# Moving the scaled-adjacency path one iteration later: its PSUM bank, its place in the five engine streams, and the semaphores that order it

A Trainium2 kernel in raw Bass, reviewed for correctness before it was run.

## The reference

~~~python
import numpy as np
import jax
import jax.numpy as jnp
def _softmax(x, axis=-1):
    return jax.nn.softmax(x, axis=axis)
def _gelu(x):
    return jax.nn.gelu(x, approximate=True)
def _silu(x):
    return jax.nn.silu(x)
def _sigmoid(x):
    return jax.nn.sigmoid(x)
def _layernorm(x, axis=-1, eps=1e-05):
    m = jnp.mean(x, axis=axis, keepdims=True)
    v = jnp.var(x, axis=axis, keepdims=True)
    return (x - m) / jnp.sqrt(v + eps)
def _scatter_add(tgt, idx, src, axis=0):
    return tgt.at[idx].add(src)
def _segment_sum(src, seg, n):
    return jax.ops.segment_sum(src, seg, n)
kernel_name = 'mk_adj_resnorm_d2_adj_r2_fb0e44'
def setup_inputs(seed: int=0):
    np.random.seed(seed)
    _w = jnp.asarray
    def _rec_inputs():
        import jax
        import jax.numpy as jnp
        _gk = jax.random.key(seed)
        x = -0.0002928 + 1 * jax.random.normal(jax.random.fold_in(_gk, 1), (32, 256, 256), jnp.float32)
        _w = (1.0 + jnp.arange(256, dtype=jnp.float32)) ** (-0.5)
        _w = _w / _w.mean()
        _pij = jnp.clip(0.015625 * _w[:, None] * _w[None, :], 0.0, 1.0)
        _a = jax.random.uniform(jax.random.fold_in(_gk, 2), (32, 256, 256)) < _pij
        _a = jnp.logical_or(_a, jnp.swapaxes(_a, -1, -2))
        _a = jnp.logical_or(_a, jnp.eye(256, dtype=bool))
        _af = _a.astype(jnp.float32)
        _af = _af * jax.random.uniform(jax.random.fold_in(_gk, 3), (32, 256, 256), jnp.float32, 0.05, 1)
        adj = _af
        return (x, adj)
    x, adj = _rec_inputs()
    def _L0_gnn_setup():
        import jax, jax.numpy as jnp
        import numpy as np
        B, N, DIN, DOUT, K = (4, 1024, 256, 256, 3)
        key = jax.random.key(seed)
        ks = jax.random.split(key, 8)
        X = jax.random.normal(ks[0], (B, N, DIN), dtype=jnp.float32)
        A = jax.random.uniform(ks[1], (B, N, N), dtype=jnp.float32)
        Wv = jax.random.normal(ks[2], (DIN, DOUT), dtype=jnp.float32) * 0.02
        bv = jax.random.normal(ks[3], (DOUT,), dtype=jnp.float32) * 0.02
        aw = jax.random.normal(ks[4], (2 * DOUT, 1), dtype=jnp.float32) * 0.05
        ab = jax.random.normal(ks[5], (1,), dtype=jnp.float32) * 0.05
        Wk = jax.random.normal(ks[6], (K, DIN, DOUT), dtype=jnp.float32) * 0.02
        bk = jax.random.normal(ks[7], (K, DOUT), dtype=jnp.float32) * 0.02
        return {'X': X, 'A': A, 'Wv': Wv, 'bv': bv, 'aw': aw, 'ab': ab, 'Wk': Wk, 'bk': bk}
    _L0_gnn_all = _L0_gnn_setup()
    _L0_gnn_in = {k: v for k, v in _L0_gnn_all.items() if k in ('Wv', 'bv', 'aw', 'ab', 'Wk', 'bk')}
    del _L0_gnn_all
    def _L1_gnn_setup():
        import jax, jax.numpy as jnp
        import numpy as np
        EPS = 1e-06
        key = jax.random.key(seed)
        k1, k2, k3 = jax.random.split(key, 3)
        B, N, F, O = (8, 2048, 256, 256)
        x = jax.random.normal(k1, (B, N, F), dtype=jnp.float32)
        adj = jax.random.uniform(k2, (B, N, N), dtype=jnp.float32)
        W = jax.random.normal(k3, (O, 2 * F), dtype=jnp.float32) * (1.0 / np.sqrt(2 * F))
        return {'x': x, 'adj': adj, 'W': W}
    _L1_gnn_all = _L1_gnn_setup()
    _L1_gnn_in = {k: v for k, v in _L1_gnn_all.items() if k in ('W',)}
    del _L1_gnn_all
    return {'x': x, 'adj': adj, 'L0_gnn_Wv': _L0_gnn_in['Wv'], 'L0_gnn_bv': _L0_gnn_in['bv'], 'L0_gnn_aw': _L0_gnn_in['aw'], 'L0_gnn_ab': _L0_gnn_in['ab'], 'L0_gnn_Wk': _L0_gnn_in['Wk'], 'L0_gnn_bk': _L0_gnn_in['bk'], 'L1_gnn_W': _L1_gnn_in['W']}
def reference(x, adj, L0_gnn_Wv, L0_gnn_bv, L0_gnn_aw, L0_gnn_ab, L0_gnn_Wk, L0_gnn_bk, L1_gnn_W):
    import jax
    import jax.numpy as jnp
    def _L0_gnn_ref(X, A, Wv, bv, aw, ab, Wk, bk):
        import jax, jax.numpy as jnp
        import numpy as np
        B, N, DIN, DOUT, K = (4, 1024, 256, 256, 3)
        d = Wv.shape[1]
        Xw = X @ Wv + bv
        sj = Xw @ aw[:d, 0]
        si = Xw @ aw[d:, 0]
        e = jax.nn.leaky_relu(sj[:, None, :] + si[:, :, None] + ab[0], negative_slope=0.2)
        alpha_matrix = A * jnp.exp(e)
        transition = alpha_matrix / (jnp.sum(alpha_matrix, axis=-1, keepdims=True) + 1e-12)
        H = jnp.zeros(X.shape[:-1] + (d,), dtype=X.dtype)
        Xk = X
        for k in range(Wk.shape[0]):
            H = H + Xk @ Wk[k] + bk[k]
            Xk = jnp.einsum('bij,bjd->bid', transition, Xk)
        return jax.nn.relu(H)
    def _L1_gnn_ref(x, adj, W):
        import jax, jax.numpy as jnp
        import numpy as np
        EPS = 1e-06
        deg = jnp.sum(adj, axis=-1, keepdims=True)
        agg = jnp.einsum('bij,bjf->bif', adj, x) / jnp.maximum(deg, EPS)
        cat = jnp.concatenate([x, agg], axis=2)
        out = jnp.einsum('bnf,of->bno', cat, W)
        return jax.nn.relu(out)
    x = _layernorm(x + _L0_gnn_ref(x, adj, L0_gnn_Wv, L0_gnn_bv, L0_gnn_aw, L0_gnn_ab, L0_gnn_Wk, L0_gnn_bk), axis=-1)
    x = _layernorm(x + _L1_gnn_ref(x, adj, L1_gnn_W), axis=-1)
    return x
_drawn_inputs = setup_inputs
def setup_inputs(seed=0):
    import zlib
    import numpy as np
    out = dict(_drawn_inputs(seed))
    spreads = {}
    factors = {'L0_gnn_Wv': 3.249, 'L0_gnn_bv': 8.0, 'L0_gnn_aw': 3.373}
    for name, (base, spread) in spreads.items():
        noise = np.random.default_rng([zlib.crc32(name.encode()), seed]).standard_normal(out[name].shape)
        drawn = base * np.exp(spread * noise) if base else spread * noise
        out[name] = jnp.asarray(drawn.astype(out[name].dtype))
    for name, factor in factors.items():
        out[name] = (out[name] * factor).astype(out[name].dtype)
    return out
~~~

## The kernel before

This version passed the check below.

~~~python
import concourse.bass as bass
from concourse import mybir
from contextlib import ExitStack
def build(nc, x_in, adj_in, wv_in, bv_in, aw_in, ab_in, wk_in, bk_in, w1_in, out):
    f32, f32r = mybir.dt.float32, mybir.dt.float32r
    ALU, ACT, AX = mybir.AluOpType, mybir.ActivationFunctionType, mybir.AxisListType
    GRAPHS, N, D = x_in.shape
    P = 128
    NB = N // P
    DB = D // P
    LN_EPS, SUM_EPS, DEG_EPS, SLOPE = 1e-5, 1e-12, 1e-6, 0.2
    COLS = 4
    SJ, SI, SI_SLOPED = 0, 1, 2
    TILE = 32
    UNROLL = 2
    FIRST_LOOPED = 2
    LOOPED = (GRAPHS - 2 - FIRST_LOOPED) // UNROLL * UNROLL
    BEFORE = list(range(-2, FIRST_LOOPED))
    AFTER = list(range(FIRST_LOOPED + LOOPED, GRAPHS + 2))
    x_rows = x_in.rearrange("g (b p) d -> g p b d", p=P)
    x_tiles = x_in.rearrange("g (q a) (d c b) -> g c a d q b", a=TILE, b=TILE, c=P // TILE)
    adj_rows = adj_in.rearrange("g (b p) d -> g p b d", p=P)
    out_rows = out.rearrange("g (b p) d -> g p b d", p=P)
    def here(base, c):
        return not isinstance(base, int) or 0 <= c < GRAPHS
    def done(base, c):
        return base + (c + 1)
    def landed(base, c, transfers=1):
        return base * (8 * transfers) + 16 * transfers * (c // 2 + 1)
    ctx = ExitStack()
    with ctx:
        def sb(name, shape, dt=f32):
            return ctx.enter_context(nc.sbuf_tensor(name, shape, dt))
        def sem(name):
            return ctx.enter_context(nc.semaphore(name))
        x = sb("x", [P, 2, NB, D])
        xs = sb("xs", [P, 2, DB, N // TILE, TILE])
        xt = sb("xt", [P, DB, N])
        adj = sb("adj", [P, 2, NB, N])
        xt_hi, xt_lo = sb("xt_hi", [P, 2, DB, N], f32r), sb("xt_lo", [P, 2, DB, N], f32r)
        u_hi, u_lo = sb("u_hi", [P, 2, NB, D], f32r), sb("u_lo", [P, 2, NB, D], f32r)
        v_hi, v_lo = sb("v_hi", [P, NB, D], f32r), sb("v_lo", [P, NB, D], f32r)
        tt_hi, tt_lo = sb("tt_hi", [P, NB, N], f32r), sb("tt_lo", [P, NB, N], f32r)
        bt_hi, bt_lo = sb("bt_hi", [P, 2, NB, N], f32r), sb("bt_lo", [P, 2, NB, N], f32r)
        x1t_hi, x1t_lo = sb("x1t_hi", [P, DB, N], f32r), sb("x1t_lo", [P, DB, N], f32r)
        g_hi, g_lo = sb("g_hi", [P, NB, D], f32r), sb("g_lo", [P, NB, D], f32r)
        steep, gentle = sb("steep", [P, NB, N]), sb("gentle", [P, NB, N])
        trans = sb("trans", [P, NB, N])
        badj = sb("badj", [P, NB, N])
        y1 = sb("y1", [P, NB, D])
        x1 = sb("x1", [P, 2, NB, D])
        y2 = sb("y2", [P, NB, D])
        res = sb("res", [P, 2, NB, D])
        scores = sb("scores", [P, NB, COLS])
        row_sum, row_inv = sb("row_sum", [P, NB]), sb("row_inv", [P, NB])
        deg, deg_inv = sb("deg", [P, NB]), sb("deg_inv", [P, NB])
        deg_scratch = sb("deg_scratch", [P, NB, N])
        bn1, bn2 = sb("bn1", [P, NB, 6]), sb("bn2", [P, NB, 6])
        mv1, mv2 = sb("mv1", [P, NB, 2]), sb("mv2", [P, NB, 2])
        ln_var, ln_rstd, ln_shift = (sb(f"ln_{name}", [P, 2, NB]) for name in ("var", "rstd", "shift"))
        w2_hi, w2_lo = sb("w2_hi", [P, DB, D + COLS], f32r), sb("w2_lo", [P, DB, D + COLS], f32r)
        w10_hi, w10_lo = sb("w10_hi", [P, DB, 2 * D], f32r), sb("w10_lo", [P, DB, 2 * D], f32r)
        wax_hi, wax_lo = sb("wax_hi", [P, DB, 2 * D], f32r), sb("wax_lo", [P, DB, 2 * D], f32r)
        wk = sb("wk", [P, 3, DB, D])
        wv = sb("wv", [P, DB, D])
        wcat = sb("wcat", [P, D // P, 2 * D])
        aw = sb("aw", [P, 2, D])
        bv, ab, bk = sb("bv", [P, D]), sb("ab", [P, 1]), sb("bk", [P, 3, D])
        bias01, bias = sb("bias01", [P, D]), sb("bias", [P, D])
        w2s = sb("w2s", [P, DB, COLS])
        score_scratch = sb("score_scratch", [P, 6, D])
        const_parts, score_const = sb("const_parts", [P, 3]), sb("score_const", [P, COLS])
        minus_half, minus_one, ln_eps = sb("minus_half", [P, NB]), sb("minus_one", [P, NB]), sb("ln_eps", [P, NB])
        ident = sb("ident", [P, P])
        def bank(name, shape):
            return ctx.enter_context(nc.psum_tensor(name, shape, f32))
        u_ps = bank("u_ps", [P, 2, 512])
        vh_ps = bank("vh_ps", [P, 2, 512])
        go_ps = bank("go_ps", [P, 2, 512])
        ta_ps = bank("ta_ps", [P, 2, 256])
        tb_ps = bank("tb_ps", [P, 2, 256])
        sj_ps = u_ps[:, :, 384:512]
        v_ps, h_ps = vh_ps[:, :, 0:D], vh_ps[:, :, D:2 * D]
        g_ps, o_ps = go_ps[:, :, 0:D], go_ps[:, :, D:2 * D]
        s_x = [sem(f"s_x{i}") for i in range(2)]
        s_xs = [sem(f"s_xs{i}") for i in range(2)]
        s_adj = [sem(f"s_adj{i}") for i in range(2)]
        s_res = [sem(f"s_res{i}") for i in range(2)]
        s_wk = [sem(f"s_wk{i}") for i in range(3)]
        s_wcat, s_wv, s_const_in, s_bk = sem("s_wcat"), sem("s_wv"), sem("s_const_in"), sem("s_bk")
        s_ident0, s_ident, s_half = sem("s_ident0"), sem("s_ident"), sem("s_half")
        s_wt = sem("s_wt")
        s_whi, s_wlo = sem("s_whi"), sem("s_wlo")
        W2, W2_COLS, W1, W0, WX, WA = range(1, 7)
        s_cols, s_parts, s_const = sem("s_cols"), sem("s_parts"), sem("s_const")
        s_bias01, s_bias = sem("s_bias01"), sem("s_bias")
        p_u, p_sj, p_tt, p_bt = sem("p_u"), sem("p_sj"), sem("p_tt"), sem("p_bt")
        p_v, p_h, p_x1t, p_g, p_o = sem("p_v"), sem("p_h"), sem("p_x1t"), sem("p_g"), sem("p_o")
        a_xt, a_u, a_tt, a_bt = sem("a_xt"), sem("a_u"), sem("a_tt"), sem("a_bt")
        a_v, a_x1t, a_g, a_exp, a_deg = sem("a_v"), sem("a_x1t"), sem("a_g"), sem("a_exp"), sem("a_deg")
        v_xt = sem("v_xt")
        v_u, v_tt, v_bt = sem("v_u"), sem("v_tt"), sem("v_bt")
        v_v, v_x1t, v_g = sem("v_v"), sem("v_x1t"), sem("v_g")
        v_degc, v_deg = sem("v_degc"), sem("v_deg")
        v_alpha, v_sum, v_inv, v_exp = sem("v_alpha"), sem("v_sum"), sem("v_inv"), sem("v_exp")
        v_hb, v_y1, v_mv1 = sem("v_hb"), sem("v_y1"), sem("v_mv1")
        v_y2, v_mv2 = sem("v_y2"), sem("v_mv2")
        g_xt = sem("g_xt")
        g_t, g_badj, g_x1, g_res = sem("g_t"), sem("g_badj"), sem("g_x1"), sem("g_res")
        block = ctx.enter_context(nc.Block())
        @block.sync
        def _(sp):
            def load_x(base, c):
                if here(base, c):
                    if here(base, c - 2):
                        sp.wait_ge(v_y1, done(base, c - 2))
                    sp.dma_start(x[:, c % 2], x_rows[base + c]).then_inc(s_x[c % 2], 16)
            def load_tiles(base, c):
                if here(base, c):
                    if here(base, c - 2):
                        sp.wait_ge(v_xt, done(base, c - 2))
                    for t in range(P // TILE):
                        sp.dma_start(xs[t * TILE:(t + 1) * TILE, c % 2], x_tiles[base + c, t]).then_inc(s_xs[c % 2], 16)
            def load_adj(base, c):
                if not here(base, c):
                    return
                if here(base, c - 2):
                    sp.wait_ge(v_alpha, done(base, c - 2))
                    sp.wait_ge(g_badj, done(base, c - 2))
                sp.dma_start(adj[:, c % 2], adj_rows[base + c]).then_inc(s_adj[c % 2], 16)
            def store(base, c):
                if here(base, c):
                    sp.wait_ge(g_res, done(base, c))
                    sp.dma_start(out_rows[base + c], res[:, c % 2]).then_inc(s_res[c % 2], 16)
            def iteration(base, k):
                load_tiles(base, k + 2)
                load_adj(base, k + 2)
                load_x(base, k + 1)
                store(base, k - 2)
            def load_wk(i):
                sp.dma_start(wk[:, i], wk_in[i].rearrange("(b p) d -> p b d", p=P)).then_inc(s_wk[i], 16)
            load_tiles(0, 0)
            load_wk(2)
            load_adj(0, 0)
            load_tiles(0, 1)
            load_wk(1)
            sp.dma_start(wcat[:], w1_in.rearrange("(b p) f -> p b f", p=P)).then_inc(s_wcat, 16)
            load_wk(0)
            load_adj(0, 1)
            load_x(0, 0)
            for k in BEFORE[2:]:
                iteration(0, k)
            with sp.Fori(0, LOOPED // UNROLL) as group:
                for k in range(FIRST_LOOPED, FIRST_LOOPED + UNROLL):
                    iteration(group * UNROLL, k)
            for k in AFTER:
                iteration(0, k)
            for slot in range(2):
                sp.wait_ge(s_res[slot], landed(0, GRAPHS - 2 + slot))
        @block.gpsimd
        def _(gp):
            nc.gpsimd.memset(ident[:], 0.0).then_inc(s_ident0, 1)
            nc.gpsimd.memset(minus_half[:], -0.5).then_inc(s_half, 1)
            nc.gpsimd.memset(minus_one[:], -1.0).then_inc(s_half, 1)
            nc.gpsimd.memset(ln_eps[:], LN_EPS).then_inc(s_half, 1)
            gp.wait_ge(s_ident0, 1)
            nc.gpsimd.affine_select(out=ident[:], in_=ident[:], compare_op=ALU.not_equal, fill=1.0, base=0,
                                    pattern=[[-1, P]], channel_multiplier=1).then_inc(s_ident, 1)
            gp.wait_ge(s_half, 3)
            def normalise(layer, mv, src, dst, finished):
                nc.gpsimd.tensor_tensor(ln_var[:, layer], mv[:, :, 1], ln_eps[:], ALU.add)
                nc.gpsimd.tensor_tensor(ln_shift[:, layer], mv[:, :, 0], minus_one[:], ALU.mult)
                gp.drain()
                nc.gpsimd.tensor_tensor(ln_rstd[:, layer], ln_var[:, layer], minus_half[:], ALU.pow)
                gp.drain()
                nc.gpsimd.tensor_tensor(ln_shift[:, layer], ln_shift[:, layer], ln_rstd[:, layer], ALU.mult)
                gp.drain()
                for b in range(NB):
                    last = nc.gpsimd.tensor_scalar(dst[:, b], src[:, b], ln_rstd[:, layer, b:b + 1], ln_shift[:, layer, b:b + 1],
                                                   ALU.mult, ALU.add)
                last.then_inc(finished, 1)
            def split_xt(base, c):
                if here(base, c):
                    gp.wait_ge(a_xt, done(base, c))
                    nc.gpsimd.tensor_tensor(xt_lo[:, c % 2], xt[:], xt_hi[:, c % 2].bitcast(f32),
                                            ALU.subtract).then_inc(g_xt, 1)
            def iteration(base, k):
                if here(base, k + 1):
                    gp.wait_ge(v_deg, done(base, k + 1))
                    if here(base, k):
                        gp.wait_ge(p_bt, done(base, k))
                    nc.gpsimd.tensor_tensor(badj[:], adj[:, (k + 1) % 2],
                                            deg_inv[:, :, None].broadcast_to([P, NB, N]), ALU.mult).then_inc(g_badj, 1)
                if here(base, k - 2):
                    gp.wait_ge(v_mv2, done(base, k - 2))
                    if here(base, k - 4):
                        gp.wait_ge(s_res[k % 2], landed(base, k - 4))
                    normalise(1, mv2, y2[:], res[:, k % 2], g_res)
                if k > -1:
                    split_xt(base, k + 2)
                if here(base, k + 1):
                    gp.wait_ge(v_inv, done(base, k + 1))
                    nc.gpsimd.tensor_tensor(trans[:], trans[:], row_inv[:, :, None].broadcast_to([P, NB, N]),
                                            ALU.mult).then_inc(g_t, 1)
                if here(base, k):
                    gp.wait_ge(v_mv1, done(base, k))
                    normalise(0, mv1, y1[:], x1[:, k % 2], g_x1)
            split_xt(0, 0)
            split_xt(0, 1)
            for k in BEFORE[1:]:
                iteration(0, k)
            with gp.Fori(0, LOOPED // UNROLL) as group:
                for k in range(FIRST_LOOPED, FIRST_LOOPED + UNROLL):
                    iteration(group * UNROLL, k)
            for k in AFTER:
                iteration(0, k)
        @block.scalar
        def _(act):
            def high(dst, src, finished):
                nc.scalar.activation(dst, src, ACT.Copy).then_inc(finished, 1)
            act.dma_start(wv[:], wv_in.rearrange("(b p) d -> p b d", p=P)).then_inc(s_wv, 16)
            act.dma_start(aw[:], aw_in.rearrange("(h d) one -> one h d", d=D).broadcast_to([P, 2, D])).then_inc(s_wv, 16)
            act.dma_start(bv[:], bv_in.rearrange("(one d) -> one d", one=1).broadcast_to([P, D])).then_inc(s_const_in, 16)
            act.dma_start(ab[:], ab_in.rearrange("(one d) -> one d", one=1).broadcast_to([P, 1])).then_inc(s_const_in, 16)
            act.dma_start(bk[:], bk_in.rearrange("(one k) d -> one k d", one=1).broadcast_to([P, 3, D])).then_inc(s_bk, 16)
            def exponentials(base, c):
                act.wait_ge(p_sj, done(base, c))
                for b in range(NB):
                    nc.scalar.activation(steep[:, b].rearrange("p (j q) -> p j q", q=P), sj_ps, ACT.Exp,
                                         bias=scores[:, b, SI:SI + 1])
                    last = nc.scalar.activation(gentle[:, b].rearrange("p (j q) -> p j q", q=P), sj_ps, ACT.Exp,
                                                bias=scores[:, b, SI_SLOPED:SI_SLOPED + 1], scale=SLOPE)
                last.then_inc(a_exp, 1)
            def degrees(base, c):
                if here(base, c):
                    act.wait_ge(s_adj[c % 2], landed(base, c))
                    for b in range(NB):
                        last = nc.scalar.activation(deg_scratch[:, b], adj[:, c % 2, b], ACT.Copy,
                                                    accum_out=deg[:, b:b + 1])
                    last.then_inc(a_deg, 1)
            def high_xt(base, c):
                if here(base, c):
                    act.wait_ge(v_xt, done(base, c))
                    high(xt_hi[:, c % 2], xt[:], a_xt)
            def high_u(base, c):
                if here(base, c):
                    act.wait_ge(p_u, done(base, c))
                    high(u_hi[:, c % 2], u_ps[:, :, 0:D], a_u)
            def iteration(base, k):
                if here(base, k):
                    act.wait_ge(p_tt, done(base, k))
                    high(tt_hi[:], tb_ps[:], a_tt)
                    high(bt_hi[:, k % 2], ta_ps[:], a_bt)
                if k != 0:
                    high_u(base, k + 1)
                else:
                    exponentials(base, 1)
                if here(base, k - 1):
                    act.wait_ge(p_x1t, done(base, k - 1))
                    high(x1t_hi[:], ta_ps[:], a_x1t)
                if here(base, k):
                    act.wait_ge(p_v, done(base, k))
                    high(v_hi[:], v_ps, a_v)
                if here(base, k + 1) and k != 0:
                    exponentials(base, k + 1)
                high_xt(base, k + 2)
                if here(base, k - 1):
                    act.wait_ge(p_g, done(base, k - 1))
                    high(g_hi[:], g_ps, a_g)
                degrees(base, k + 2)
            act.wait_ge(s_wk[2], 16)
            high(w2_hi[:, :, 0:D], wk[:, 2], s_whi)
            high_xt(0, 0)
            act.wait_ge(s_cols, 1)
            high(w2_hi[:, :, D:D + COLS], w2s[:], s_whi)
            degrees(0, 0)
            act.wait_ge(s_wk[1], 16)
            high(w10_hi[:, :, 0:D], wk[:, 1], s_whi)
            act.wait_ge(g_xt, done(0, 0))
            high_xt(0, 1)
            high_u(0, 0)
            exponentials(0, 0)
            act.wait_ge(s_wk[0], 16)
            high(w10_hi[:, :, D:2 * D], wk[:, 0], s_whi)
            act.wait_ge(s_wt, 1)
            high(wax_hi[:, :, D:2 * D], v_ps, s_whi)
            high(wax_hi[:, :, 0:D], h_ps, s_whi)
            high_u(0, 1)
            act.wait_ge(v_deg, done(0, 0))
            degrees(0, 1)
            for k in BEFORE[2:]:
                iteration(0, k)
            with act.Fori(0, LOOPED // UNROLL) as group:
                for k in range(FIRST_LOOPED, FIRST_LOOPED + UNROLL):
                    iteration(group * UNROLL, k)
            for k in AFTER:
                iteration(0, k)
        @block.vector
        def _(dve):
            def low(dst, src, hi, finished):
                nc.vector.tensor_tensor(dst, src, hi.bitcast(f32), ALU.subtract).then_inc(finished, 1)
            nc.vector.memset(w2s[:], 0.0).then_inc(s_parts, 1)
            nc.vector.memset(score_const[:], 0.0).then_inc(s_parts, 1)
            dve.wait_ge(s_parts, 2)
            dve.wait_ge(s_wv, 16 * 2)
            for b in range(DB):
                for col in (SJ, SI):
                    nc.vector.scalar_tensor_tensor(score_scratch[:, 2 * b + col], wv[:, b], 1.0, aw[:, col], ALU.mult,
                                                   ALU.mult, accum_out=w2s[:, b, col:col + 1]).then_inc(s_parts, 1)
            dve.wait_ge(s_parts, 2 + 4)
            nc.vector.tensor_scalar(w2s[:, :, SI_SLOPED], w2s[:, :, SI], SLOPE, None, ALU.mult).then_inc(s_cols, 1)
            def score_constant():
                dve.wait_ge(s_const_in, 16 * 2)
                for col in (SJ, SI):
                    nc.vector.scalar_tensor_tensor(score_scratch[:, 4 + col], bv[:], 1.0, aw[:, col], ALU.mult,
                                                   ALU.mult, accum_out=const_parts[:, col:col + 1]).then_inc(s_parts, 1)
                dve.wait_ge(s_parts, 2 + 6)
                nc.vector.scalar_tensor_tensor(score_const[:, SI:SI + 1], const_parts[:, 0:1], ab[:],
                                               const_parts[:, 1:2], ALU.add, ALU.add).then_inc(s_const, 1)
                dve.wait_ge(s_const, 1)
                nc.vector.tensor_scalar(score_const[:, SI_SLOPED:SI_SLOPED + 1], score_const[:, SI:SI + 1], SLOPE,
                                        None, ALU.mult).then_inc(s_const, 1)
                dve.wait_ge(s_const, 2)
            def summed_biases():
                dve.wait_ge(s_bk, 16)
                nc.vector.tensor_tensor(bias01[:], bk[:, 0], bk[:, 1], ALU.add).then_inc(s_bias01, 1)
                dve.wait_ge(s_bias01, 1)
                nc.vector.tensor_tensor(bias[:], bias01[:], bk[:, 2], ALU.add).then_inc(s_bias, 1)
                dve.wait_ge(s_bias, 1)
            def degrees(base, c):
                if here(base, c):
                    if here(base, c - 1):
                        dve.wait_ge(g_badj, done(base, c - 1))
                    dve.wait_ge(a_deg, done(base, c))
                    nc.vector.tensor_scalar(deg_inv[:], deg[:], DEG_EPS, None, ALU.max).then_inc(v_degc, 1)
                    dve.wait_ge(v_degc, done(base, c))
                    nc.vector.reciprocal(deg_inv[:], deg_inv[:]).then_inc(v_deg, 1)
            def split_u(base, c):
                if here(base, c):
                    dve.wait_ge(a_u, done(base, c))
                    nc.vector.tensor_tensor(scores[:], u_ps[:, :, D:D + COLS],
                                            score_const[:, None, :].broadcast_to([P, NB, COLS]), ALU.add)
                    low(u_lo[:, c % 2], u_ps[:, :, 0:D], u_hi[:, c % 2], v_u)
            def transpose_x(base, c):
                if here(base, c):
                    if here(base, c - 1):
                        dve.wait_ge(g_xt, done(base, c - 1))
                    dve.wait_ge(s_xs[c % 2], landed(base, c, P // TILE))
                    nc.vector.transpose(xt[:].rearrange("p d n -> p (d n)"),
                                        xs[:, c % 2].rearrange("p d q b -> p (d q b)")).then_inc(v_xt, 1)
            def edge_weights(base, c):
                if here(base, c):
                    dve.wait_ge(a_exp, done(base, c))
                    nc.vector.tensor_tensor(steep[:], steep[:], gentle[:], ALU.max).then_inc(v_exp, 1)
                    dve.wait_ge(v_exp, done(base, c))
                    for b in range(NB):
                        last = nc.vector.scalar_tensor_tensor(trans[:, b], adj[:, c % 2, b], 1.0, steep[:, b],
                                                              ALU.mult, ALU.mult, accum_out=row_sum[:, b:b + 1])
                    last.then_inc(v_alpha, 1)
            def row_inverse(base, c):
                if here(base, c):
                    dve.wait_ge(v_alpha, done(base, c))
                    nc.vector.tensor_scalar(row_inv[:], row_sum[:], SUM_EPS, None, ALU.add).then_inc(v_sum, 1)
                    dve.wait_ge(v_sum, done(base, c))
                    nc.vector.reciprocal(row_inv[:], row_inv[:]).then_inc(v_inv, 1)
            def statistics(base, c, y, written, bn, mv, finished):
                dve.wait_ge(written, done(base, c))
                for b in range(NB):
                    nc.vector.bn_stats(bn[:, b], y[:, b])
                dve.drain()
                for b in range(NB):
                    last = nc.vector.bn_aggr(mv[:, b], bn[:, b])
                last.then_inc(finished, 1)
            def iteration(base, k):
                degrees(base, k + 1)
                if here(base, k):
                    dve.wait_ge(a_tt, done(base, k))
                    low(tt_lo[:], tb_ps[:], tt_hi[:], v_tt)
                    dve.wait_ge(a_bt, done(base, k))
                    low(bt_lo[:, k % 2], ta_ps[:], bt_hi[:, k % 2], v_bt)
                if here(base, k - 2):
                    dve.wait_ge(p_o, done(base, k - 2))
                    if here(base, k - 3):
                        dve.wait_ge(g_res, done(base, k - 3))
                    nc.vector.scalar_tensor_tensor(y2[:], o_ps, 0.0, x1[:, (k - 2) % 2], ALU.max,
                                                   ALU.add).then_inc(v_y2, 1)
                    statistics(base, k - 2, y2[:], v_y2, bn2[:], mv2[:], v_mv2)
                if k != 0:
                    split_u(base, k + 1)
                else:
                    edge_weights(base, 1)
                if here(base, k - 1):
                    dve.wait_ge(a_x1t, done(base, k - 1))
                    low(x1t_lo[:], ta_ps[:], x1t_hi[:], v_x1t)
                if here(base, k):
                    dve.wait_ge(a_v, done(base, k))
                    low(v_lo[:], v_ps, v_hi[:], v_v)
                transpose_x(base, k + 2)
                if k != 0:
                    edge_weights(base, k + 1)
                if here(base, k - 1):
                    dve.wait_ge(a_g, done(base, k - 1))
                    low(g_lo[:], g_ps, g_hi[:], v_g)
                row_inverse(base, k + 1)
                if here(base, k):
                    dve.wait_ge(p_h, done(base, k))
                    nc.vector.tensor_tensor(y1[:], h_ps, bias[:, None, :].broadcast_to([P, NB, D]),
                                            ALU.add).then_inc(v_hb, 1)
                    dve.wait_ge(v_hb, done(base, k))
                    dve.wait_ge(s_x[k % 2], landed(base, k))
                    nc.vector.scalar_tensor_tensor(y1[:], y1[:], 0.0, x[:, k % 2], ALU.max,
                                                   ALU.add).then_inc(v_y1, 1)
                    statistics(base, k, y1[:], v_y1, bn1[:], mv1[:], v_mv1)
            transpose_x(0, 0)
            dve.wait_ge(s_whi, W2)
            low(w2_lo[:, :, 0:D], wk[:, 2], w2_hi[:, :, 0:D], s_wlo)
            dve.wait_ge(s_whi, W2_COLS)
            low(w2_lo[:, :, D:D + COLS], w2s[:], w2_hi[:, :, D:D + COLS], s_wlo)
            score_constant()
            degrees(0, 0)
            dve.wait_ge(s_whi, W1)
            low(w10_lo[:, :, 0:D], wk[:, 1], w10_hi[:, :, 0:D], s_wlo)
            transpose_x(0, 1)
            split_u(0, 0)
            edge_weights(0, 0)
            row_inverse(0, 0)
            dve.wait_ge(s_whi, W0)
            low(w10_lo[:, :, D:2 * D], wk[:, 0], w10_hi[:, :, D:2 * D], s_wlo)
            dve.wait_ge(s_whi, WA)
            low(wax_lo[:, :, D:2 * D], v_ps, wax_hi[:, :, D:2 * D], s_wlo)
            low(wax_lo[:, :, 0:D], h_ps, wax_hi[:, :, 0:D], s_wlo)
            split_u(0, 1)
            summed_biases()
            for k in BEFORE[2:]:
                iteration(0, k)
            with dve.Fori(0, LOOPED // UNROLL) as group:
                for k in range(FIRST_LOOPED, FIRST_LOOPED + UNROLL):
                    iteration(group * UNROLL, k)
            for k in AFTER:
                iteration(0, k)
        @block.tensor
        def _(pe):
            def product(dst, left, right, b, first):
                left_hi, left_lo = left
                right_hi, right_lo = right
                rows = slice(b * P, (b + 1) * P)
                for lh, rh in ((left_hi, right_lo), (left_lo, right_hi), (left_hi, right_hi)):
                    for kb in range(2):
                        last = nc.tensor.matmul(dst, lh[:, kb, rows], rh[:, kb], start=first, stop=True,
                                                skip_group_check=True)
                        first = False
                return last
            def transposed(dst, src):
                for c in range(2):
                    for r in range(2):
                        last = nc.tensor.transpose(dst[:, c, r * P:(r + 1) * P], src[:, r, c * P:(c + 1) * P],
                                                   ident[:])
                return last
            def u_product(base, c):
                if here(base, c):
                    pe.wait_ge(g_xt, done(base, c))
                    if here(base, c - 1):
                        pe.wait_ge(a_exp, done(base, c - 1))
                    for b in range(NB):
                        last = product(u_ps[:, b, 0:D + COLS], (xt_hi[:, c % 2], xt_lo[:, c % 2]), (w2_hi, w2_lo), b,
                                       True)
                    last.then_inc(p_u, 1)
            def broadcast_sj(base, c):
                if here(base, c):
                    pe.wait_ge(v_u, done(base, c))
                    for b in range(NB):
                        last = nc.tensor.transpose(sj_ps[:, b], scores[:, b, SJ:SJ + 1].broadcast_to([P, P]), ident[:])
                    last.then_inc(p_sj, 1)
            def transpose_b(base, c):
                if here(base, c):
                    pe.wait_ge(g_badj, done(base, c))
                    transposed(ta_ps, badj).then_inc(p_bt, 1)
            def transpose_t(base, c):
                if here(base, c):
                    pe.wait_ge(g_t, done(base, c))
                    transposed(tb_ps, trans).then_inc(p_tt, 1)
            def iteration(base, k):
                if here(base, k):
                    if here(base, k - 1):
                        pe.wait_ge(v_hb, done(base, k - 1))
                    for b in range(NB):
                        product(vh_ps[:, b], (xt_hi[:, k % 2], xt_lo[:, k % 2]), (w10_hi, w10_lo), b, True)
                if k != 0:
                    u_product(base, k + 1)
                else:
                    broadcast_sj(base, 1)
                if here(base, k - 1):
                    pe.wait_ge(g_x1, done(base, k - 1))
                    if here(base, k):
                        pe.wait_ge(v_bt, done(base, k))
                    transposed(ta_ps, x1[:, (k - 1) % 2]).then_inc(p_x1t, 1)
                if here(base, k):
                    pe.wait_ge(v_tt, done(base, k))
                    for b in range(NB):
                        last = product(v_ps[:, b], (tt_hi, tt_lo), (u_hi[:, k % 2], u_lo[:, k % 2]), b, False)
                    last.then_inc(p_v, 1)
                if k != 0:
                    broadcast_sj(base, k + 1)
                if here(base, k - 1):
                    if here(base, k - 2):
                        pe.wait_ge(v_y2, done(base, k - 2))
                    pe.wait_ge(v_x1t, done(base, k - 1))
                    for b in range(NB):
                        last = product(go_ps[:, b], (x1t_hi, x1t_lo), (wax_hi, wax_lo), b, True)
                    last.then_inc(p_g, 1)
                if here(base, k):
                    pe.wait_ge(v_v, done(base, k))
                    for b in range(NB):
                        last = product(h_ps[:, b], (tt_hi, tt_lo), (v_hi, v_lo), b, False)
                    last.then_inc(p_h, 1)
                transpose_b(base, k + 1)
                if here(base, k - 1):
                    pe.wait_ge(v_g, done(base, k - 1))
                    for b in range(NB):
                        last = product(o_ps[:, b], (bt_hi[:, (k - 1) % 2], bt_lo[:, (k - 1) % 2]), (g_hi, g_lo), b,
                                       False)
                    last.then_inc(p_o, 1)
                transpose_t(base, k + 1)
            pe.wait_ge(s_ident, 1)
            pe.wait_ge(s_wlo, W2_COLS)
            u_product(0, 0)
            pe.wait_ge(s_wcat, 16)
            transposed(v_ps, wcat[:, :, 0:D])
            transposed(h_ps, wcat[:, :, D:2 * D]).then_inc(s_wt, 1)
            broadcast_sj(0, 0)
            transpose_b(0, 0)
            u_product(0, 1)
            transpose_t(0, 0)
            pe.wait_ge(s_wlo, WA)
            for k in BEFORE[2:]:
                iteration(0, k)
            with pe.Fori(0, LOOPED // UNROLL) as group:
                for k in range(FIRST_LOOPED, FIRST_LOOPED + UNROLL):
                    iteration(group * UNROLL, k)
            for k in AFTER:
                iteration(0, k)
_INS = ["x", "adj", "L0_gnn_Wv", "L0_gnn_bv", "L0_gnn_aw", "L0_gnn_ab", "L0_gnn_Wk", "L0_gnn_bk", "L1_gnn_W"]
def kernel(**inputs):
    import numpy as np
    import concourse.bacc as bacc
    from concourse.bass_utils import run_bass_kernel_spmd
    nc = bacc.Bacc("TRN2", target_bir_lowering=False, num_devices=1)
    arrays, args = {}, []
    for name in _INS:
        a = np.ascontiguousarray(inputs[name])
        arrays[f"in_{name}"] = a
        args.append(nc.dram_tensor(f"in_{name}", a.shape, mybir.dt.from_np(a.dtype), kind="ExternalInput").ap())
    out = nc.dram_tensor("result", arrays["in_x"].shape, mybir.dt.float32, kind="ExternalOutput").ap()
    build(nc, *args, out)
    r = run_bass_kernel_spmd(nc, [arrays], core_ids=[0])
    return r.results[0]["result"]
~~~

## The change

The change delays degrees, `badj` and its transpose by one graph. Both adjacency transposes now share `tb_ps` in turn, which leaves `ta_ps` to the `x1` transpose alone. The transition transpose is issued between the two `vh_ps` products. On VectorE, the second residual and the `x` transpose move earlier, so PE waits less for each.

~~~diff
--- before.py
+++ after.py
@@ -184,13 +184,13 @@
                     gp.wait_ge(a_xt, done(base, c))
                     nc.gpsimd.tensor_tensor(xt_lo[:, c % 2], xt[:], xt_hi[:, c % 2].bitcast(f32),
                                             ALU.subtract).then_inc(g_xt, 1)
             def iteration(base, k):
-                if here(base, k + 1):
-                    gp.wait_ge(v_deg, done(base, k + 1))
-                    if here(base, k):
-                        gp.wait_ge(p_bt, done(base, k))
-                    nc.gpsimd.tensor_tensor(badj[:], adj[:, (k + 1) % 2],
+                if here(base, k):
+                    gp.wait_ge(v_deg, done(base, k))
+                    if here(base, k - 1):
+                        gp.wait_ge(p_bt, done(base, k - 1))
+                    nc.gpsimd.tensor_tensor(badj[:], adj[:, k % 2],
                                             deg_inv[:, :, None].broadcast_to([P, NB, N]), ALU.mult).then_inc(g_badj, 1)
                 if here(base, k - 2):
                     gp.wait_ge(v_mv2, done(base, k - 2))
                     if here(base, k - 4):
@@ -249,9 +249,8 @@
             def iteration(base, k):
                 if here(base, k):
                     act.wait_ge(p_tt, done(base, k))
                     high(tt_hi[:], tb_ps[:], a_tt)
-                    high(bt_hi[:, k % 2], ta_ps[:], a_bt)
                 if k != 0:
                     high_u(base, k + 1)
                 else:
                     exponentials(base, 1)
@@ -260,15 +259,17 @@
                     high(x1t_hi[:], ta_ps[:], a_x1t)
                 if here(base, k):
                     act.wait_ge(p_v, done(base, k))
                     high(v_hi[:], v_ps, a_v)
+                    act.wait_ge(p_bt, done(base, k))
+                    high(bt_hi[:, k % 2], tb_ps[:], a_bt)
                 if here(base, k + 1) and k != 0:
                     exponentials(base, k + 1)
                 high_xt(base, k + 2)
                 if here(base, k - 1):
                     act.wait_ge(p_g, done(base, k - 1))
                     high(g_hi[:], g_ps, a_g)
-                degrees(base, k + 2)
+                degrees(base, k + 1)
             act.wait_ge(s_wk[2], 16)
             high(w2_hi[:, :, 0:D], wk[:, 2], s_whi)
             high_xt(0, 0)
             act.wait_ge(s_cols, 1)
@@ -285,10 +286,8 @@
             act.wait_ge(s_wt, 1)
             high(wax_hi[:, :, D:2 * D], v_ps, s_whi)
             high(wax_hi[:, :, 0:D], h_ps, s_whi)
             high_u(0, 1)
-            act.wait_ge(v_deg, done(0, 0))
-            degrees(0, 1)
             for k in BEFORE[2:]:
                 iteration(0, k)
             with act.Fori(0, LOOPED // UNROLL) as group:
                 for k in range(FIRST_LOOPED, FIRST_LOOPED + UNROLL):
@@ -352,8 +351,9 @@
                 if here(base, c):
                     dve.wait_ge(a_exp, done(base, c))
                     nc.vector.tensor_tensor(steep[:], steep[:], gentle[:], ALU.max).then_inc(v_exp, 1)
                     dve.wait_ge(v_exp, done(base, c))
+                    dve.wait_ge(s_adj[c % 2], landed(base, c))
                     for b in range(NB):
                         last = nc.vector.scalar_tensor_tensor(trans[:, b], adj[:, c % 2, b], 1.0, steep[:, b],
                                                               ALU.mult, ALU.mult, accum_out=row_sum[:, b:b + 1])
                     last.then_inc(v_alpha, 1)
@@ -371,21 +371,20 @@
                 for b in range(NB):
                     last = nc.vector.bn_aggr(mv[:, b], bn[:, b])
                 last.then_inc(finished, 1)
             def iteration(base, k):
-                degrees(base, k + 1)
-                if here(base, k):
-                    dve.wait_ge(a_tt, done(base, k))
-                    low(tt_lo[:], tb_ps[:], tt_hi[:], v_tt)
-                    dve.wait_ge(a_bt, done(base, k))
-                    low(bt_lo[:, k % 2], ta_ps[:], bt_hi[:, k % 2], v_bt)
+                degrees(base, k)
                 if here(base, k - 2):
                     dve.wait_ge(p_o, done(base, k - 2))
                     if here(base, k - 3):
                         dve.wait_ge(g_res, done(base, k - 3))
                     nc.vector.scalar_tensor_tensor(y2[:], o_ps, 0.0, x1[:, (k - 2) % 2], ALU.max,
                                                    ALU.add).then_inc(v_y2, 1)
                     statistics(base, k - 2, y2[:], v_y2, bn2[:], mv2[:], v_mv2)
+                if here(base, k):
+                    dve.wait_ge(a_tt, done(base, k))
+                    low(tt_lo[:], tb_ps[:], tt_hi[:], v_tt)
+                transpose_x(base, k + 2)
                 if k != 0:
                     split_u(base, k + 1)
                 else:
                     edge_weights(base, 1)
@@ -394,9 +393,10 @@
                     low(x1t_lo[:], ta_ps[:], x1t_hi[:], v_x1t)
                 if here(base, k):
                     dve.wait_ge(a_v, done(base, k))
                     low(v_lo[:], v_ps, v_hi[:], v_v)
-                transpose_x(base, k + 2)
+                    dve.wait_ge(a_bt, done(base, k))
+                    low(bt_lo[:, k % 2], tb_ps[:], bt_hi[:, k % 2], v_bt)
                 if k != 0:
                     edge_weights(base, k + 1)
                 if here(base, k - 1):
                     dve.wait_ge(a_g, done(base, k - 1))
@@ -416,9 +416,8 @@
             low(w2_lo[:, :, 0:D], wk[:, 2], w2_hi[:, :, 0:D], s_wlo)
             dve.wait_ge(s_whi, W2_COLS)
             low(w2_lo[:, :, D:D + COLS], w2s[:], w2_hi[:, :, D:D + COLS], s_wlo)
             score_constant()
-            degrees(0, 0)
             dve.wait_ge(s_whi, W1)
             low(w10_lo[:, :, 0:D], wk[:, 1], w10_hi[:, :, 0:D], s_wlo)
             transpose_x(0, 1)
             split_u(0, 0)
@@ -473,35 +472,38 @@
                     last.then_inc(p_sj, 1)
             def transpose_b(base, c):
                 if here(base, c):
                     pe.wait_ge(g_badj, done(base, c))
-                    transposed(ta_ps, badj).then_inc(p_bt, 1)
+                    transposed(tb_ps, badj).then_inc(p_bt, 1)
             def transpose_t(base, c):
                 if here(base, c):
                     pe.wait_ge(g_t, done(base, c))
+                    if here(base, c - 1):
+                        pe.wait_ge(v_bt, done(base, c - 1))
                     transposed(tb_ps, trans).then_inc(p_tt, 1)
             def iteration(base, k):
                 if here(base, k):
                     if here(base, k - 1):
                         pe.wait_ge(v_hb, done(base, k - 1))
                     for b in range(NB):
                         product(vh_ps[:, b], (xt_hi[:, k % 2], xt_lo[:, k % 2]), (w10_hi, w10_lo), b, True)
+                        if b == 0:
+                            transpose_t(base, k)
                 if k != 0:
                     u_product(base, k + 1)
                 else:
                     broadcast_sj(base, 1)
                 if here(base, k - 1):
                     pe.wait_ge(g_x1, done(base, k - 1))
-                    if here(base, k):
-                        pe.wait_ge(v_bt, done(base, k))
                     transposed(ta_ps, x1[:, (k - 1) % 2]).then_inc(p_x1t, 1)
                 if here(base, k):
                     pe.wait_ge(v_tt, done(base, k))
                     for b in range(NB):
                         last = product(v_ps[:, b], (tt_hi, tt_lo), (u_hi[:, k % 2], u_lo[:, k % 2]), b, False)
                     last.then_inc(p_v, 1)
                 if k != 0:
                     broadcast_sj(base, k + 1)
+                transpose_b(base, k)
                 if here(base, k - 1):
                     if here(base, k - 2):
                         pe.wait_ge(v_y2, done(base, k - 2))
                     pe.wait_ge(v_x1t, done(base, k - 1))
@@ -512,26 +514,22 @@
                     pe.wait_ge(v_v, done(base, k))
                     for b in range(NB):
                         last = product(h_ps[:, b], (tt_hi, tt_lo), (v_hi, v_lo), b, False)
                     last.then_inc(p_h, 1)
-                transpose_b(base, k + 1)
                 if here(base, k - 1):
                     pe.wait_ge(v_g, done(base, k - 1))
                     for b in range(NB):
                         last = product(o_ps[:, b], (bt_hi[:, (k - 1) % 2], bt_lo[:, (k - 1) % 2]), (g_hi, g_lo), b,
                                        False)
                     last.then_inc(p_o, 1)
-                transpose_t(base, k + 1)
             pe.wait_ge(s_ident, 1)
             pe.wait_ge(s_wlo, W2_COLS)
             u_product(0, 0)
             pe.wait_ge(s_wcat, 16)
             transposed(v_ps, wcat[:, :, 0:D])
             transposed(h_ps, wcat[:, :, D:2 * D]).then_inc(s_wt, 1)
             broadcast_sj(0, 0)
-            transpose_b(0, 0)
             u_product(0, 1)
-            transpose_t(0, 0)
             pe.wait_ge(s_wlo, WA)
             for k in BEFORE[2:]:
                 iteration(0, k)
             with pe.Fori(0, LOOPED // UNROLL) as group:
~~~

## The check

The check is the build for the chip, then a run in the instruction-level simulator with its race detector on. The run must end, and the outputs must be finite and agree with the reference within bounds. The ways it can end:

A. it passes
B. a data race: two accesses to the same memory (SBUF, PSUM or DRAM) that nothing orders, a PSUM bank conflict among them
C. a semaphore race: a wait that different increments can meet, or an increment or clear that is not ordered with a wait and can change what the wait sees
D. deadlock or hang: instructions wait on each other for ever, whether the build finds the cycle, the simulator stops, or the run times out
E. NaN or inf turns up in an output or on the way
F. wrong values: finite, but they differ from the reference by more than the check allows
G. a read of memory that was never written or still holds another tile's data, or an access out of bounds
H. the build refuses the kernel: no space, an operand or instruction that the hardware rules do not allow, or a check of the builder such as low-precision accumulation
I. the chip stops the program with an error

## The review, before the run

Numbers used: 32 graphs, BEFORE = -2..1, 28 looped trips (14 groups of 2), AFTER = 30..33. Iteration k is traced on every engine.

**`tb_ps`, now with two writers per trip.** This place deserves the least trust.
- `transpose_t(k)` writes. ACT reads after `p_tt`, and DVE reads after `a_tt` and raises `v_tt`.
- PE passes `pe.wait_ge(v_tt, done(base, k))` before the v product, so `transpose_b(k)` overwrites only after both reads.
- ACT reads again after `p_bt`, and DVE after `a_bt`, raising `v_bt`.
- The next `transpose_t` holds on `pe.wait_ge(v_bt, done(base, c - 1))`. The bank is never shared by two engines at once.

**`ta_ps`.** It has only the x1 transpose left. PE waits `v_x1t(k-1)` before the go product, so the write in k+1 is safe without the deleted `v_bt` wait.

**`bt_hi`/`bt_lo`.** The o product for k-1 in iteration k is covered by the `v_bt` wait in `transpose_t(k)`. In iteration 32 that call is skipped. `v_g` ≥ 32 comes from a DVE instruction after `bt_lo(31)`, so the read is still ordered. The slot's overwrite follows `p_bt(k)`, which PE raises after o(k-2).

**`deg`, `deg_inv`, `badj`.**
- ACT rewrites `deg` for k+1 only after `act.wait_ge(p_bt, done(base, k))`. That implies g_badj(k), then v_deg(k), so DVE has read `deg`. The deleted prologue wait is replaced by this chain.
- `deg_inv(k)` waits for g_badj(k-1).
- `badj(k)` waits for p_bt(k-1).

**`adj`.** DVE used to learn of its arrival through `a_deg`, and that order is gone for `edge_weights(k+1)`. The new `dve.wait_ge(s_adj[c % 2], landed(base, c))` replaces it. For c=3 in the first group it asks for 32, which is loads 1 and 3. For c=4 it asks for 48, which is loads 0, 2 and 4. The refill waits for `v_alpha(c)` and `g_badj(c)`, after both waiters on that semaphore, so no later increment can meet an earlier wait.

**`trans`, `steep`, `row_inv`.** DVE waits `a_tt(k)` before `edge_weights(k+1)`, so the transpose and GpSimd scaling are done. ACT waits `p_tt(k)` before `exponentials(k+1)`, also in the k=0 branch.

**`xt`.** The earlier `transpose_x(k+2)` still waits g_xt(k+1), which follows a_xt(k+1). `xt_hi` for k+2 is written after p_v(k), so PE has finished with that slot.

**`tt_hi`/`tt_lo`.** p_tt(k) now comes after h(k-1) in PE order, so overwriting is safe.

**Deadlock, iteration k.**
- PE needs g_t(k) and v_bt(k-1), both from trip k-1.
- `transpose_b(k)` follows `broadcast_sj(k+1)`, whose v_u(k+1) DVE raises before it waits on `a_bt(k)`.
- g_badj(k) needs v_deg(k), the first DVE work of trip k. Its a_deg(k) ends ACT's trip k-1, or comes from the prologue for k=0.
- The early y2 needs p_o(k-2), the last PE work of trip k-1.
- SP reaches `load_tiles(k+2)` after g_res(k-3), which needs only trip k-1 work.
- At k=0, `broadcast_sj(1)` needs v_u ≥ 2 from the prologue, and g_t ≥ 1 comes from GpSimd's iteration -1. No cycle appears.

**Counts.** GpSimd raises g_badj in trips 0..31. p_bt, a_bt, v_bt, a_deg and v_deg each reach 32. Trips 32 and 33 are guarded by `here`.

**PSUM accumulation.** The transpose between `vh_ps` blocks lands in another bank. The PSUM page of the Trainium skill says a start clears bits only in its own bank and quadrants, so v and h still accumulate onto the right partials.

**Shapes and numerics.** `ta_ps` and `tb_ps` have the same shape and dtype, and the arithmetic is unchanged. No tile or semaphore is added.

A 0.90, B 0.04, C 0.01, D 0.02, E 0.005, F 0.01, G 0.005, H 0.005, I 0.005

Forecast: A

## The result

The version passed the check.

## An earlier try

An earlier version of this change failed with a data race:

~~~text
RaceCondition: Single-core race (core 0)
READ(adj) without proper synchronization with prior op WRITE(adj) that updates s_adj1 to 256, but this READ only waited on s_adj1 >= 240. The prior op is SDMA packets on HWDGE queue of SP (qSPDynamicHW) engines 0,1,2,3,4,5,6,7,8,9,10,11,12,13,14,15 (#220 on engine 0).
Prior Instruction I-162 :  SP DMACopy wait:S[g_badj]>=R[SP_tmp_96] out=[dt.float32@adj_set+512:[[1024, 128], [256, 2], [1, 256]], R64[SP_bcreg0_lo:SP_bcreg0_hi]] in=[dt.float32@in_adj_set:R[SP_tmp_142][[256, 128], [32768, 2], [1, 256]], R64[SP_bcreg0_lo:SP_bcreg0_hi]] queue=qSPDynamicHW mode=Copy oob_is_err=True cce_op=AluOpType.bypass single_packet=False ant_dge_precooked=True  update:S[s_adj1]+=16
Current Instruction I-847 : DVE TensorScalarPtr wait:S[v_exp]>=32 out=[dt.float32@trans_set:[[512, 128], [1, 256]], dt.float32@row_sum_set:[[2, 128], [1, 1]]] in=[dt.float32@adj_set+512:[[1024, 128], [1, 256]], 1, dt.float32@steep_set:[[512, 128], [1, 256]]] op0=AluOpType.mult reverse0=False op1=AluOpType.mult reverse1=False apply_transpose=False is_tensor_scalar_addr=False is_scalar_tensor_tensor=True is_tensor_tensor_scan=False negate_second_output=False 
Prior Instruction Traceback:
[cut]
~~~

From that version to this one:

~~~diff
--- before.py
+++ after.py
@@ -352,6 +352,7 @@
                     dve.wait_ge(a_exp, done(base, c))
                     nc.vector.tensor_tensor(steep[:], steep[:], gentle[:], ALU.max).then_inc(v_exp, 1)
                     dve.wait_ge(v_exp, done(base, c))
+                    dve.wait_ge(s_adj[c % 2], landed(base, c))
                     for b in range(NB):
                         last = nc.vector.scalar_tensor_tensor(trans[:, b], adj[:, c % 2, b], 1.0, steep[:, b],
                                                               ALU.mult, ALU.mult, accum_out=row_sum[:, b:b + 1])
~~~

## Which parts matter

Each of these was run through the same check:

- the change without its part at lines 188 to 264 (from `if here(base, k + 1):`) of the kernel before: read memory that it had not written, or went out of bounds ("RuntimeError: Attempt to read data for psum tensor ta_ps (id: 4) accessed memory that's uninitialized")
- the change without its part at lines 375 to 398 (from `degrees(base, k + 1)`) of the kernel before: deadlocked ("DeadlockException: Deadlock detected! / simulate(): machine quiescent with 57 timeline(s) still parked — deadlock: /   core 0 I-1000: parked on DeviceAcquire { device: Engine { engine: PE, component: WAIT_STAGE }, role: OTHER, parts: DeviceParts { mask: 65535, mode: 0 } }")
- the change without its part at lines 420 to 481 (from `degrees(0, 0)`) of the kernel before: failed with a data race ("RaceCondition: Single-core race (core 0) / WRITE(deg_inv) without proper synchronization with prior op READ(deg_inv) which is Pool instruction #14, but this WRITE is only synchronized with Pool instructions through #12. / Prior Instruction I-203 :  PL TensorTensor wait:S[v_deg]>=1 out=[dt.float32@badj_set:[[512, 128], [1, 512]]] in=[dt.float32@adj_set:[[1024, 128], [1, 512]], dt.float32@deg_inv_set:[[2, 128], [1, 2], [0, 256]]] op=AluOpType.mult  update:S[g_badj]++1")

## Why

**`adj` read by `edge_weights`: decided by the earlier try.** Before the change, DVE ran `degrees(base, k + 1)` ahead of `edge_weights(base, k + 1)`. Its `a_deg` wait carried ACT's `s_adj` wait with it. The change delays `degrees` to graph k, so that cover goes.

- The earlier try lacked `dve.wait_ge(s_adj[c % 2], landed(base, c))` and raced. The report has `v_exp>=32`, which is `done(0, 31)`, so c = 31 in trip k = 30. The needed value is 256 (sixteen odd graphs times 16), and DVE had only 240, the value for c = 29.
- That one added line is the whole difference to the version that passed.
- A likely reason for c = 31: `transpose_x(k + 2)` runs before `edge_weights(k + 1)`. It waits for tiles that SP queues after `load_adj(k + 1)`. At k = 30 there is no graph 32, so this accidental cover is missing. This is inferred from the code, not run.

**`ta_ps` and the readers of `bt`.** `transpose_b` now writes `tb_ps`, so ACT must read `tb_ps` after `act.wait_ge(p_bt, done(base, k))`. With lines 188 to 264 left out, ACT still copies `ta_ps` in trip 0. The first transpose of `x1` comes only in trip 1, so the bank is unwritten. The run reports exactly `ta_ps` as uninitialised.

**`degrees` and `badj` must move together.** With lines 375 to 398 left out, DVE opens trip 0 with `degrees(0, 1)`, which waits for g_badj ≥ 1. The prologue's `degrees(0, 0)` is already gone, so nothing before that point raises `v_deg`. GpSimd opens its trip 0 with a wait for v_deg ≥ 1, ahead of the multiply that raises `g_badj`. Each waits for the other, and the run deadlocked. The printed line names only a parked PE instruction, so this cycle is read from the code.

**The prologue call had to go.** With lines 420 to 481 left out, `degrees(0, 0)` runs twice. The second call has no graph -1, so it skips the `g_badj` wait and rewrites `deg_inv`. `badj(0)`, released by the first `v_deg`, may still be reading it. The run names `deg_inv` and a Pool instruction with `v_deg]>=1`.

**`tb_ps`, used twice per trip.** `transpose_b(k)` follows `pe.wait_ge(v_tt, done(base, k))` in PE order. DVE raises `v_tt` after ACT's read and its own. `transpose_t(k + 1)` waits for `v_bt` of graph k. By the code the same order also follows from two other waits of PE: `g_t` of graph k + 1, which rests on `v_inv` of graph k + 1, and `v_hb` of graph k. DVE raises both after its `bt_lo` subtraction for graph k, so the `v_bt` wait states directly an order that already holds.

**`deg`.** ACT runs `degrees(base, k + 1)` after waiting for p_bt(k). That rests on g_badj(k), hence on v_deg(k), so DVE has read the old sums.

**Not settled.** No run isolates the `v_bt` wait: the third run leaves it out, but it also puts `transpose_b` back on `ta_ps`, and it stopped on `deg_inv`. Nor does any run isolate the transpose placed between the two `vh_ps` products, the earlier `transpose_x`, the moved ACT `degrees` or the removed `v_bt` wait on `ta_ps`. Those rest on the code and on the pass of the whole.

## On a chip

No run on a chip is shown. The PSUM page of the Trainium skill says that two engines on one bank and quadrant at once raise an error and can corrupt data, so `tb_ps`, now written twice a trip by PE and read by ACT and DVE, relies on its semaphore chain there. That the chain suffices on hardware rests on the code and on the simulated pass.

## The review in hindsight

The forecast was right. The deciding step was the `adj` paragraph: "that order is gone for `edge_weights(k+1)`", followed by the new `s_adj` wait worked out for c = 3 and c = 4. The earlier try failed at exactly that place for lack of exactly that line.

The `deg_inv` and deadlock steps also match the runs. The review counted one `v_deg` per graph and had `deg_inv(k)` wait for g_badj(k-1). The third run broke that with a second call for graph 0, and the second run broke the order between `v_deg` and `g_badj`.

One weakness is the ranking. The review gave `tb_ps` the least trust, yet no run shown failed there. All four failures came from `adj`, `ta_ps`, `deg_inv` and the handshake between `degrees` and `badj`. The review also worked the `adj` wait in numbers only for c = 3 and c = 4. The last graph, c = 31, is where the earlier try was caught, although the same formula covers it.

## What to carry to other kernels

When a stage moves to a later trip, list every buffer whose arrival another engine learned only through that stage's semaphore, and give each such reader that now runs ahead of the stage its own wait. Work the last trips by hand, because the earlier try was caught on the last graph. Move the prologue call, the producer and the consumers together: the runs with one part left behind gave an unwritten read, a deadlock and a race.
